# A change to a kernel

A Trainium2 kernel in raw Bass. Each change is traced through the code before it is run; then its result is given, and at the end why.

## The kernel

This version passes the check below. Parts that the changes do not touch are left out, as marked.

~~~python
from contextlib import ExitStack
import concourse.bass as bass
from concourse import mybir
F32 = mybir.dt.float32
BF16 = mybir.dt.bfloat16
I32 = mybir.dt.int32
ALU = mybir.AluOpType
ACT = mybir.ActivationFunctionType
AX = mybir.AxisListType
P = 128
B, SQ, D = 64, 64, 128
SK = 128
H, DH = 16, 8
EPS = 1e-5
SCALE = DH ** -0.5
MASKED = -1000000000.0
NT = B * SQ // P
NU = 4
ROW = 2 * D + 2
VW = 32
def cross_attention(nc, rows, xres, ident, wts, slots, x, ctx_in, mask, Wq, bq, Wk, bk, Wv, bv, Wo, bo, ident_in, heads_in):
# ... lines 22 to 24 left out
    with ExitStack() as ctx:
        def sb(name, shape, dt=F32):
            return ctx.enter_context(nc.sbuf_tensor(name, shape, dt))
# ... lines 28 to 38 left out
        halfs = sb("halfs", [P, 1])
# ... lines 40 to 42 left out
        stats, aggr, veps, rstd = sb("stats", [P, 2, 6]), sb("aggr", [P, 2, 2]), sb("veps", [P, 2]), sb("rstd", [P, 2])
        xn = sb("xn", [P, 2, D])
        xt = sb("xt", [P, 2, 384])
# ... lines 46 to 54 left out
        S = [psum("S0"), psum("S1")]
# ... lines 56 to 70 left out
        def run(eng, step, tail):
            for i in range(3):
                step(i, i % 2)
            with eng.Fori(3, NT - 3, 2) as i:
                step(i, 1)
                step(i + 1, 0)
            for i in range(NT - 3, NT):
                step(i, i % 2)
            tail(NT)
        def from_(i, k):
            return not isinstance(i, int) or i >= k
        def has(i, k):
            return not isinstance(i, int) or i + k < NT
# ... lines 84 to 86 left out
        def _(sp):
            def load(i, p):
                sp.dma_start(xres[:, bass.ds(i, 1), :], x_t[bass.ds(i, 1)].rearrange("n p d -> p n d")).then_inc(tile_in[p], 16)
                sp.dma_start(cin[:, p], ctx_t[bass.ds(i, 1)].rearrange("n k b d -> k (n b) d")).then_inc(tile_in[p], 16)
                sp.dma_start(mki[0:1, p, :], mask_t[bass.ds(i, 1)].rearrange("n a c -> (n a) c")).then_inc(tile_in[p], 16)
# ... lines 92 to 96 left out
            with sp.Fori(2, NT - 1, 2) as i:
                for p in range(2):
                    sp.wait_ge(s["turned"], i + p - 1)
# ... lines 100 to 109 left out
        def _(pool):
            nc.gpsimd.memset(mki[:, :, :], 0).then_inc(ones_set, 1)
            nc.gpsimd.memset(halfs[:, :], -0.5).then_inc(ones_set, 1)
# ... lines 113 to 115 left out
            def power(i, p):
                pool.wait_ge(s["veps_ready"], i + 1)
                nc.gpsimd.tensor_tensor(rstd[:, p:p + 1], veps[:, p:p + 1], halfs[:, :], ALU.pow).then_inc(s["rstd_ready"], 1)
            def prepare(i, p):
                pool.wait_ge(tile_in[p], 48 * (half(i, p) + 1))
                if from_(i, 2):
                    pool.wait_ge(s["logits_ready"], NU * (i - 1))
                pool.wait_ge(s["stats_ready"], i + 1)
                pool.wait_ge(s["xn_ready"], i + 1)
                nc.gpsimd.tensor_tensor(xres[:, bass.ds(i, 1), :], xres[:, bass.ds(i, 1), :],
                                        bor[:, :].rearrange("p (n d) -> p n d", n=1), ALU.add).then_inc(s["residual_ready"], 1)
                nc.gpsimd.tensor_scalar(mkb[:, p, :], mki[:, p, :], MASKED, None, ALU.mult).then_inc(s["mask_ready"], 1)
            def spread(i, p):
                pool.wait_ge(s["q_out"], i + 1)
                if from_(i, 2):
                    pool.wait_ge(s["logits_ready"], NU * (i - 1))
                for b in range(2):
                    if b and from_(i, 1) and has(i, 1):
                        power(i + 1, 1 - p)
                    nc.gpsimd.tensor_tensor(
# ... lines 136 to 138 left out
                        ALU.mult).then_inc(s["q_spread"], 1)
# ... lines 140 to 147 left out
            nc.gpsimd.memset(wts["pad"][:, 2 * D:2 * D + 1].bitcast(I32), 1 << 20).then_inc(ones_set, 1)
# ... lines 149 to 157 left out
        def _(act):
# ... lines 159 to 172 left out
            def evacuate(i, u):
# ... lines 174 to 177 left out
                nc.scalar.activation(pts[:, u, :], PT[u % 2][:, :], ACT.Copy).then_inc(s["pt_out"], 1)
            def turned_out(i, p):
                act.wait_ge(s["turned"], i + 1)
                if from_(i, 2):
                    act.wait_ge(s["q_ready"], i - 1)
                nc.scalar.activation(xt[:, p, :], TB[:, 0:384], ACT.Copy).then_inc(s["turned_out"], 1)
            def k_out(i, p):
                act.wait_ge(s["kv_ready"], i + 1)
                if from_(i, 2):
                    act.wait_ge(s["logits_ready"], NU * (i - 1))
# ... lines 188 to 193 left out
            def ot_out(i):
                act.wait_ge(s["ot_ready"], i + 1)
                if from_(i, 1):
                    act.wait_ge(s["y_ready"], i)
                nc.scalar.activation(ot[:, :, :, :], KO[0:64, 256:512].rearrange("p (b t q) -> p t b q", b=2, t=2),
                                     ACT.Copy).then_inc(s["ot_out"], 1)
            def o_out(i):
# ... lines 201 to 203 left out
                nc.scalar.activation(osum[:, :], OB[:, :], ACT.Copy).then_inc(s["osum_ready"], 1)
            def step(i, p):
# ... lines 206 to 225 left out
            def tail(i):
                exp(i - 1, 3)
                evacuate(i - 1, 2)
                ot_out(i - 2)
                evacuate(i - 1, 3)
                o_out(i - 1)
                ot_out(i - 1)
# ... lines 233 to 237 left out
        def _(dve):
            def unit(i, u):
                n = NU * i + u
                lg = S[u % 2][:, :].rearrange("p (c k) -> p c k", k=SK)
                dve.wait_ge(s["logits_ready"], n + 1)
# ... lines 243 to 246 left out
                nc.vector.tensor_tensor(dif[:, u, :].rearrange("p (c k) -> p c k", k=SK), lg,
                                        mx[:, u % 2, :].rearrange("p (c a) -> p c a", a=1).broadcast_to([P, 4, SK]),
                                        ALU.subtract).then_inc(s["dif_ready"], 1)
            def norm(i, p):
                dve.wait_ge(tile_in[p], 48 * (half(i, p) + 1))
                xin = xres[:, bass.ds(i, 1), :]
                nc.vector.bn_stats(stats[:, p, :], xin.rearrange("p n d -> p (n d)")).then_inc(s["stats_ready"], 1)
                dve.wait_ge(s["stats_ready"], i + 1)
            def aggregate(i, p):
                nc.vector.bn_aggr(aggr[:, p, :], stats[:, p, :]).then_inc(s["aggr_ready"], 1)
                dve.wait_ge(s["aggr_ready"], i + 1)
                nc.vector.tensor_scalar(veps[:, p:p + 1], aggr[:, p, 1:2], EPS, None, ALU.add).then_inc(s["veps_ready"], 1)
            def scale(i, p):
                dve.wait_ge(s["rstd_ready"], i + 1)
                if from_(i, 2):
                    dve.wait_ge(s["turned"], i - 1)
                nc.vector.tensor_scalar(xn[:, p, :].rearrange("p (n d) -> p n d", n=1), xres[:, bass.ds(i, 1), :],
                                        aggr[:, p, 0:1], rstd[:, p:p + 1], ALU.subtract, ALU.mult).then_inc(s["xn_ready"], 1)
            def kv_out(i, p):
# ... lines 266 to 268 left out
                for b in range(2):
                    nc.vector.tensor_tensor(vx[:, p, b, :, 0:16],
                                            VY[:, P * b:P * b + P].rearrange("p (j w) -> p j w", j=8),
                                            bvr[:, :].rearrange("p (j w) -> p j w", j=8), ALU.add).then_inc(s["kv_out"], 1)
            def divide(i):
                dve.wait_ge(s["o_turned"], i + 1)
                if from_(i, 1):
                    dve.wait_ge(s["ot_ready"], i)
                nc.vector.reciprocal(rc[:, :].rearrange("p (b u j) -> p b u j", b=2, j=2), o_ps[:, :, :, :, 16]).then_inc(s["rc_ready"], 1)
                dve.wait_ge(s["rc_ready"], i + 1)
                for t in range(2):
                    r = slice(64 * t, 64 * t + 64)
                    for b in range(2):
                        nc.vector.tensor_tensor(on[r, b, :].rearrange("p (u j d) -> p u j d", u=NU, j=2), o_ps[r, b, :, :, 8 * t:8 * t + 8],
                                                rc[r, 8 * b:8 * b + 8].rearrange("p (u j a) -> p u j a", j=2, a=1).broadcast_to([64, NU, 2, 8]),
                                                ALU.mult).then_inc(s["on_ready"], 1)
            def add(i):
                dve.wait_ge(s["y_ready"], i + 1)
                dve.wait_ge(s["residual_ready"], i + 1)
                nc.vector.tensor_tensor(xres[:, bass.ds(i, 1), :], VY[:, 256:384].rearrange("p (n d) -> p n d", n=1),
                                        xres[:, bass.ds(i, 1), :], ALU.add).then_inc(s["x1_ready"], 1)
            def step(i, p):
# ... lines 291 to 306 left out
            def tail(i):
                add(i - 2)
                divide(i - 1)
                add(i - 1)
# ... lines 311 to 319 left out
        def _(pe):
            def logits(i, u, p):
# ... lines 322 to 337 left out
                last.then_inc(s["logits_ready"], 1)
# ... lines 339 to 346 left out
            def values(i, u, p):
# ... lines 348 to 351 left out
                if u == 0 and from_(i, 1):
                    pe.wait_ge(s["on_ready"], 4 * i)
# ... lines 354 to 364 left out
            def turn(i, p):
                pe.wait_ge(s["xn_ready"], i + 1)
# ... lines 367 to 371 left out
                nc.tensor.transpose(TB[:, 256:384], xn[:, p, :], ident[:, :]).then_inc(s["turned"], 1)
            def keys_values(i, p):
                pe.wait_ge(s["turned_out"], i + 1)
# ... lines 375 to 386 left out
            def queries(i, p):
                pe.wait_ge(s["turned_out"], i + 1)
                nc.tensor.matmul(TB[:, 384:512], wq[:, :], xt[:, p, 256:384], start=True, stop=True).then_inc(s["q_ready"], 1)
            def output_divided(i):
                pe.wait_ge(s["on_ready"], 4 * (i + 1))
                pe.wait_ge(s["k_out"], (i + 3) if has(i, 2) else NT)
            def turn_output(i):
                for b in range(2):
                    last = nc.tensor.transpose(KO[0:64, 256 + b * P:384 + b * P], on[:, b, :], ident[:, :])
                last.then_inc(s["ot_ready"], 1)
            def project(i):
                pe.wait_ge(s["ot_out"], i + 1)
                pe.wait_ge(s["kv_out"], 2 * (i + 4) if has(i, 3) else 2 * NT)
# ... lines 400 to 404 left out
                last.then_inc(s["y_ready"], 1)
            def step(i, p):
# ... lines 407 to 434 left out
            def tail(i):
                output_divided(i - 2)
                turn_prob(i - 1, 2)
                turn_output(i - 2)
                values(i - 1, 0, 1)
                values(i - 1, 1, 1)
                turn_prob(i - 1, 3)
                values(i - 1, 2, 1)
                project(i - 2)
                values(i - 1, 3, 1)
                turn_sums(i - 1)
                output_divided(i - 1)
                turn_output(i - 1)
                project(i - 1)
            pe.wait_ge(const_in, 16 * NCONST)
            pe.wait_ge(ones_set, 4)
            turn(0, 0)
# ... lines 452 to 458 stand in the diff
    with ExitStack() as ctx:
        def sb(name, shape, dt=F32):
            return ctx.enter_context(nc.sbuf_tensor(name, shape, dt))
        def psum(name):
# ... lines 463 to 465 left out
        xt = sb("g_xt", [D, NB, 512])
        xs = sb("g_xs", [D, 512])
        low = sb("g_low", [LR + 1, NB, 512])
        val = sb("g_val", [P, NB, T4, P])
        silu = sb("g_silu", [P, NB, 512])
# ... lines 471 to 476 stand in the diff
        qg, ki, am = (sb("g_" + n, [P, 2, 512]) for n in ("qg", "ki", "am"))
        gneg, gmag = sb("g_gneg", [P, 512]), sb("g_gmag", [P, 512])
        sq, on, og = sb("g_sq", [P, 512]), sb("g_on", [P, 512]), sb("g_og", [P, 512])
        ms, meps, rms = sb("g_ms", [P, 16]), sb("g_meps", [P, 16]), sb("g_rms", [P, 16])
        halfs = sb("g_halfs", [P, 16])
        Z, Q, K, A, O, T, U, V = (psum("g" + n) for n in "ZQKAOTUV")
        s = {n: sem("g_" + n) for n in (
            "set_up", "x_kept", "stats_ready", "aggr_ready", "veps_ready", "rstd_ready", "xn_ready", "turned", "turned_out", "low_ready",
# ... lines 485 to 491 stand in the diff
            for c in range(3):
                step(c)
            with eng.Fori(3, NB - 2, 1) as c:
                step(c)
            step(NB - 2)
            step(NB - 1)
            tail(NB)
        def from_(c, k):
            return c >= k if isinstance(c, int) else k <= 3
        def has(c, k):
            return c + k < NB if isinstance(c, int) else k <= 2
        def cols(t, c):
            return t[:, bass.ds(c, 1), :].rearrange("p a n -> p (a n)")
        @block.gpsimd
        def _(pool):
            nc.gpsimd.memset(halfs[:, :], -0.5).then_inc(s["set_up"], 1)
            nc.gpsimd.memset(low[:, :, :], 1.0).then_inc(s["set_up"], 1)
            nc.gpsimd.memset(am[:, :, :], 0.0).then_inc(s["set_up"], 1)
            nc.gpsimd.memset(reset[:, :], 1.0).then_inc(s["set_up"], 1)
            pool.wait_ge(s["set_up"], 4)
            nc.gpsimd.memset(reset[:, 0:512:SQ], 0.0).then_inc(s["set_up"], 3)
            def keep(c):
                pool.wait_ge(s["turned_out"], c + 1)
                nc.gpsimd.tensor_copy(cols(xt, c), xs[:, :]).then_inc(s["x_kept"], 1)
            def power(c):
                pool.wait_ge(s["veps_ready"], c + 1)
                nc.gpsimd.tensor_tensor(rstd[:, :], veps[:, :], halfs[:, 0:T4], ALU.pow).then_inc(s["rstd_ready"], 1)
            def total(n, par):
                pool.wait_ge(s["log_ready"], n + 1)
                nc.gpsimd.tensor_tensor(neg[:, par, :], neg[:, par, :], mag[:, par, :], ALU.add).then_inc(s["tot_ready"], 1)
            def gate_total(c):
                pool.wait_ge(s["glog_ready"], c + 1)
                nc.gpsimd.tensor_tensor(gneg[:, :], gneg[:, :], gmag[:, :], ALU.add).then_inc(s["gsum_ready"], 1)
# ... lines 525 to 549 stand in the diff
                act.wait_ge(s["turned"], c + 1)
                if from_(c, 1):
                    act.wait_ge(s["v_ready"], c)
                    act.wait_ge(s["x_kept"], c)
                nc.scalar.activation(xs[:, :], T[:, :], ACT.Copy).then_inc(s["turned_out"], 1)
            def low_out(c):
                act.wait_ge(s["low_ready"], c + 1)
                nc.scalar.activation(low[0:LR, bass.ds(c, 1), :].rearrange("p a n -> p (a n)"), T[0:LR, :], ACT.Copy).then_inc(s["low_out"], 1)
            def v_out(c):
                act.wait_ge(s["v_ready"], c + 1)
                nc.scalar.activation(val[:, bass.ds(c, 1), :, :].rearrange("p a t n -> p (a t n)"), V[:, :], ACT.Copy).then_inc(s["v_out"], 1)
            def front(n, par):
                act.wait_ge(s["z_ready"], n + 1)
                if not isinstance(n, int) or n >= 2:
                    act.wait_ge(s["cum_ready"], n - 1)
                nc.scalar.activation(neg[:, par, :], Z[:, :], ACT.Relu, scale=-1.0)
                nc.scalar.activation(mag[:, par, :], Z[:, :], ACT.Abs).then_inc(s["mag_ready"], 1)
                act.wait_ge(s["mag_ready"], n + 1)
                nc.scalar.activation(mag[:, par, :], mag[:, par, :], ACT.Exp, scale=-1.0).then_inc(s["exp_ready"], 1)
                act.wait_ge(s["exp_ready"], n + 1)
                nc.scalar.activation(mag[:, par, :], mag[:, par, :], ACT.Ln, bias=1.0).then_inc(s["log_ready"], 1)
# ... lines 571 to 589 left out
            def o_out(c):
                act.wait_ge(s["o_ready"], HG * (c + 1))
                if from_(c, 1):
                    act.wait_ge(s["ot_ready"], c)
                    act.wait_ge(s["ms_ready"], c)
                nc.scalar.activation(on[:, :], O[:, :], ACT.Copy).then_inc(s["o_out"], 1)
                act.wait_ge(s["o_out"], c + 1)
                nc.scalar.activation(sq[:, :], on[:, :], ACT.Square).then_inc(s["sq_ready"], 1)
            def step(c):
                for h in range(HG):
                    n = HG * c + h
                    if h == 1 and has(c, 1):
                        low_out(c + 1)
                    if h == 3 and has(c, 1):
                        v_out(c + 1)
                    if h < 3 or has(c, 1):
                        back(n + 1, (h + 1) % 2)
                    if h == 0 and has(c, 1):
# ... lines 608 to 619 stand in the diff
            gate_front(0)
            v_out(0)
            gate_sigmoid(0)
            front(1, 1)
            back(0, 0)
            front(2, 0)
            run(act, step, lambda c: o_out(c - 1))
        @block.vector
        def _(dve):
            def norm(c):
                for t in range(T4):
                    last = nc.vector.bn_stats(stats[:, t, :], xres[:, bass.ds(c * T4 + t, 1), :].rearrange("p n d -> p (n d)"))
                last.then_inc(s["stats_ready"], 1)
                dve.wait_ge(s["stats_ready"], c + 1)
            def aggregate(c):
                for t in range(T4):
                    last = nc.vector.bn_aggr(aggr[:, t, :], stats[:, t, :])
                last.then_inc(s["aggr_ready"], 1)
                dve.wait_ge(s["aggr_ready"], c + 1)
                nc.vector.tensor_scalar(veps[:, :], aggr[:, :, 1], EPS, None, ALU.add).then_inc(s["veps_ready"], 1)
            def unit(n, par, c):
# ... lines 641 to 644 left out
                nc.vector.scalar_tensor_tensor(out=qg[:, par, :], in0=Q[:, :], scalar=DK ** -0.5, in1=decay[:, par, :],
                                               op0=ALU.mult, op1=ALU.mult).then_inc(s["qg_ready"], 1)
# ... lines 647 to 652 left out
                nc.vector.tensor_tensor(ki[:, par, :], K[:, :], grow[:, par, :], ALU.mult).then_inc(s["ki_ready"], 1)
            def scan(n, par):
# ... lines 655 to 657 left out
                nc.vector.tensor_tensor_scan(cum[:, par, :], reset[:, :], neg[:, par, :], 0.0, ALU.mult, ALU.add).then_inc(s["cum_ready"], 1)
            def mask(n, par):
                for b in range(2):
                    r = slice(b * SQ, b * SQ + SQ)
                    nc.vector.copy_predicated(am[r, par, :].rearrange("p (t i) -> p t i", t=T4)[:, :, r],
                                              wts["causal"][r, :].rearrange("p (a i) -> p a i", a=1).broadcast_to([SQ, T4, SQ]),
                                              A[r, 0:T4 * SQ].rearrange("p (t i) -> p t i", t=T4)).then_inc(s["am_ready"], 1)
            def make_silu(c):
                dve.wait_ge(s["gsig_ready"], c + 1)
                nc.vector.tensor_tensor(cols(silu, c), T[:, :], gneg[:, :], ALU.mult).then_inc(s["silu_ready"], 1)
            def mean_square(c):
                dve.wait_ge(s["sq_ready"], c + 1)
                nc.vector.tensor_reduce(ms[:, :], sq[:, :].rearrange("p (a v) -> p a v", v=DV), AX.X, ALU.add).then_inc(s["ms_ready"], 1)
                dve.wait_ge(s["ms_ready"], c + 1)
                nc.vector.tensor_scalar(meps[:, :], ms[:, :], 1.0 / DV, EPS, ALU.mult, ALU.add).then_inc(s["meps_ready"], 1)
            def over_rms(c):
                dve.wait_ge(s["rms_ready"], c + 1)
                nc.vector.tensor_tensor(on[:, :].rearrange("p (a v) -> p a v", v=DV), on[:, :].rearrange("p (a v) -> p a v", v=DV),
                                        rms[:, :].rearrange("p (a b) -> p a b", b=1).broadcast_to([P, 16, DV]),
                                        ALU.mult).then_inc(s["on_ready"], 1)
            def gate(c):
                dve.wait_ge(s["ot_ready"], c + 1)
                dve.wait_ge(s["silu_ready"], c + 1)
                if from_(c, 1):
                    dve.wait_ge(s["y_ready"], c)
                nc.vector.scalar_tensor_tensor(out=og[:, :], in0=U[:, :], scalar=wts["gnw"][:, :], in1=cols(silu, c),
                                               op0=ALU.mult, op1=ALU.mult).then_inc(s["og_ready"], 1)
            def add(c):
# ... lines 686 to 691 stand in the diff
                    dve.wait_ge(s["turned"], c)
                for t in range(T4):
                    last = nc.vector.tensor_scalar(xn[:, t:t + 1, :], xres[:, bass.ds(c * T4 + t, 1), :],
                                                   aggr[:, t, 0:1], rstd[:, t:t + 1], ALU.subtract, ALU.mult)
                last.then_inc(s["xn_ready"], 1)
# ... lines 697 to 702 stand in the diff
                    if h > 0 or from_(c, 1):
                        mask(n - 1, (h + 1) % 2)
                    if h == 0 and from_(c, 2):
# ... lines 706 to 711 stand in the diff
                        aggregate(c + 2)
                    if h == 2:
                        if has(c, 2):
                            scale(c + 2)
# ... lines 716 to 721 stand in the diff
                            add(c - 2)
            def tail(c):
                dve.wait_ge(s["a_ready"], HG * c)
# ... lines 725 to 736 stand in the diff
                norm(c)
                aggregate(c)
                scale(c)
            make_silu(0)
            scan(0, 0)
            run(dve, step, tail)
        @block.tensor
        def _(pe):
            def turn(c):
                pe.wait_ge(s["xn_ready"], c + 1)
                if from_(c, 1):
                    pe.wait_ge(s["silu_ready"], c)
                for t in range(T4):
                    last = nc.tensor.transpose(T[:, t * P:t * P + P], xn[:, t, :], ident[:, :])
                last.then_inc(s["turned"], 1)
            def gate_low_rank(c):
                pe.wait_ge(s["turned_out"], c + 1)
                nc.tensor.matmul(T[0:LR, :], wts["wgk1"][:, :], xs[:, :], start=True, stop=True).then_inc(s["low_ready"], 1)
            def gate_values(c):
                pe.wait_ge(s["low_out"], c + 1)
                nc.tensor.matmul(T[:, :], wts["wg"][:, :], xs[:, :], start=True, stop=True).then_inc(s["gate_ready"], 1)
                if from_(c, 4) or not isinstance(c, int):
                    pe.wait_ge(s["x2_ready"], c - 3)
# ... lines 760 to 766 left out
            def queries(n, c, h):
# ... lines 768 to 771 left out
                nc.tensor.matmul(Q[:, :], wts["wq"][:, h * P:h * P + P], cols(xt, c), start=True, stop=True).then_inc(s["q_ready"], 1)
            def keys(n, c, h):
# ... lines 774 to 779 left out
                nc.tensor.matmul(K[:, :], wts["wk"][:, h * P:h * P + P], cols(xt, c), start=True, stop=True).then_inc(s["k_ready"], 1)
# ... lines 781 to 799 left out
            def turn_output(c):
                pe.wait_ge(s["on_ready"], c + 1)
                if from_(c, 1):
                    pe.wait_ge(s["og_ready"], c)
                for t in range(T4):
                    last = nc.tensor.transpose(U[:, t * P:t * P + P], on[:, t * P:t * P + P], ident[:, :])
                last.then_inc(s["ot_ready"], 1)
            def project(c):
                pe.wait_ge(s["og_ready"], c + 1)
                pe.wait_ge(s["v_out"], c + 4 if not isinstance(c, int) or c + 4 < NB else NB)
                if isinstance(c, int) and c >= NB - 2:
                    pe.wait_ge(s["x2_ready"], c)
                for t in range(T4):
                    last = nc.tensor.matmul(V[:, t * P:t * P + P], og[:, t * P:t * P + P], wts["wo"][:, :], start=True, stop=True)
                last.then_inc(s["y_ready"], 1)
            def step(c):
# ... lines 816 to 839 left out
            def tail(c):
                products(HG * c - 1, 1)
                outputs(HG * c - 2, 0, c - 1, 2)
                outputs(HG * c - 1, 1, c - 1, 3)
                turn_output(c - 2)
                project(c - 2)
                turn_output(c - 1)
                project(c - 1)
            pe.wait_ge(s["set_up"], NSET)
# ... lines 849 to 858 left out
            run(pe, step, tail)
def experts(nc, rows, xres, ident, wts, slots, out):
    NE, F = 8, 512
    NS = (B * SQ + NE * (P - 1)) // P
    FC = F // P
    DEEP = 6
    NB, T4 = NT // 4, 4
    out_rows = out.rearrange("b s d -> (b s) d")
    slot_rows = slots.rearrange("(n p) w -> n p w", p=P)
    with ExitStack() as ctx:
        def sb(name, shape, dt=F32):
            return ctx.enter_context(nc.sbuf_tensor(name, shape, dt))
        def psum(name):
# ... lines 872 to 880 stand in the diff
        cnt, inc = sb("e_cnt", [P, NE, NT]), sb("e_inc", [P, NE, NT])
        num, base = sb("e_num", [P, NE]), sb("e_base", [P, NE])
        numi = sb("e_numi", [P, NE], I32)
        ends, ones = sb("e_ends", [P, NE]), sb("e_ones", [P, NE])
        start = sb("e_start", [P, NT, NE])
        below = sb("e_below", [P, NS, NE])
        who, whoi = sb("e_who", [P, NS]), sb("e_whoi", [P, NS], I32)
        sx = sb("e_sx", [P, DEEP, ROW])
        sxt = sb("e_sxt", [D, 2, P])
        act_a, act_h, act_t = sb("e_a", [P, 2, F]), sb("e_h", [P, 2, F]), sb("e_t", [P, 2, FC, P])
        fin = sb("e_fin", [P, DEEP, D])
# ... lines 892 to 898 stand in the diff
        sx_in, stored = ([sem(f"e_{n}{b}") for b in range(DEEP)] for n in ("sx_in", "stored"))
        block = ctx.enter_context(nc.Block())
        def run(eng, step, tail):
            for j in range(DEEP):
                step(j, j, 0)
            with eng.Fori(1, (NS - 1) // DEEP, 1) as r:
                for b in range(DEEP):
                    step(r * DEEP + b, b, r)
            for j in range(NS - (NS - 1) % DEEP - 1, NS):
                step(j, j % DEEP, j // DEEP)
            tail(NS)
        def from_(j, k):
            return j >= k if isinstance(j, int) else True
        def has(j, k):
            return j + k < NS if isinstance(j, int) else True
        @block.sync
        def _(sp):
            def load(j, b, r):
                if from_(j, DEEP):
                    sp.wait_ge(stored[b], 16 * r)
                sp.dma_start(sx[:, b, :], slot_rows[bass.ds(j, 1)].rearrange("n p w -> (n p) w")).then_inc(sx_in[b], 16)
            sp.wait_ge(s["scattered"], 16 * NT)
# ... lines 921 to 935 stand in the diff
                nc.gpsimd.indirect_dma_start(out=slots, out_offset=bass.IndirectOffsetOnAxis(ap=posi[:, t:t + 1], axis=0),
                                             in_=rows[:, t, :], in_offset=None).then_inc(s["scattered"], 16)
            held = pool.alloc_register("last_token")
            pool.reg_mov(held, B * SQ - 1)
            last_token = pool.snap(held, min_val=0, max_val=B * SQ - 1)
            def store(j, b, r):
                pool.wait_ge(s["fin_ready"], j + 1)
                pool.sem_inc(s["passed"], 1)
                nc.gpsimd.indirect_dma_start(
                    out=out_rows, out_offset=bass.IndirectOffsetOnAxis(ap=sx[:, b, 2 * D:2 * D + 1].bitcast(I32), axis=0),
                    in_=fin[:, b, :], in_offset=None, bounds_check=last_token, oob_is_err=False).then_inc(stored[b], 16)
            def all_stored(j):
                for b in range(DEEP):
                    pool.wait_ge(stored[b], 16 * ((NS - b + DEEP - 1) // DEEP))
            run(pool, store, all_stored)
        @block.scalar
# ... lines 952 to 960 stand in the diff
            def turned_out(j, p):
                act.wait_ge(s["sx_turned"], j + 1)
                if from_(j, 2):
                    act.wait_ge(s["h_ready"], j - 1)
                nc.scalar.activation(sxt[:, p, :], XT[:, 0:P], ACT.Copy).then_inc(s["sx_out"], 1)
# ... lines 966 to 970 left out
            def at_out(j, p):
                act.wait_ge(s["at_ready"], j + 1)
                if from_(j, 2):
                    act.wait_ge(s["y_ready"], j - 1)
                nc.scalar.activation(act_t[:, p, :, :], AT[:, :].rearrange("p (c k) -> p c k", c=FC), ACT.Copy).then_inc(s["at_out"], 1)
            def step(j, b, r):
                p = b % 2
                if has(j, 1):
                    turned_out(j + 1, 1 - p)
                if from_(j, 1):
                    at_out(j - 1, 1 - p)
                silu(j, p)
            turned_out(0, 0)
# ... lines 984 to 1004 stand in the diff
                ins.then_inc(s["chain"], 1)
                dve.wait_ge(s["chain"], done[0])
# ... lines 1007 to 1012 stand in the diff
            then(nc.vector.tensor_reduce(mx[:, :], lg[:, :, :], AX.X, ALU.max))
            nc.vector.tensor_tensor(dif[:, :, :], lg[:, :, :], over(mx[:, :].rearrange("p (t a) -> p t a", a=1), [P, NT, NE]),
                                    ALU.subtract).then_inc(s["route"], 3)
            dve.wait_ge(s["route"], 3)
            then(nc.vector.scalar_tensor_tensor(out=eq[:, :, :], in0=dif[:, :, :], scalar=0.0,
                                                in1=over(wts["order"][:, :].rearrange("p (a e) -> p a e", a=1), [P, NT, NE]),
                                                op0=ALU.is_equal, op1=ALU.mult))
            then(nc.vector.tensor_reduce(first[:, :], eq[:, :, :], AX.X, ALU.min))
            nc.vector.tensor_tensor(hot[:, :, :], over(first[:, :].rearrange("p (t a) -> p t a", a=1), [P, NT, NE]),
                                    over(wts["order"][:, :].rearrange("p (a e) -> p a e", a=1), [P, NT, NE]),
                                    ALU.is_equal).then_inc(s["route"], 1)
            dve.wait_ge(s["exp_ready"], 1)
            then(nc.vector.tensor_reduce(ssum[:, :], ex[:, :, :], AX.X, ALU.add))
            then(nc.vector.reciprocal(rows[:, :, 2 * D + 1], ssum[:, :]))
            dve.wait_ge(s["ranks_ready"], 1)
            then(nc.vector.tensor_copy(cnt[:, :, :], LG[:, 256:512].rearrange("p (t e) -> p e t", e=NE)))
            then(nc.vector.tensor_tensor_scan(inc[:, :, :].rearrange("p e t -> p (e t)"), wts["again"][:, :],
                                              cnt[:, :, :].rearrange("p e t -> p (e t)"), 0.0, ALU.mult, ALU.add))
            then(nc.vector.tensor_scalar(numi[:, :], inc[:, :, NT - 1], float(P - 1), None, ALU.add))
            then(nc.vector.tensor_scalar(numi[:, :], numi[:, :], 7, None, ALU.arith_shift_right))
            then(nc.vector.tensor_copy(num[:, :], numi[:, :]))
            then(nc.vector.tensor_tensor_scan(ends[:, :], ones[:, :], num[:, :], 0.0, ALU.mult, ALU.add))
            then(nc.vector.tensor_tensor(base[:, :], ends[:, :], num[:, :], ALU.subtract))
# ... lines 1036 to 1045 left out
            nc.vector.tensor_scalar(whoi[:, :], who[:, :], float(NE - 1), None, ALU.min).then_inc(s["who_ready"], 1)
            def gate(j, p):
# ... lines 1048 to 1050 left out
                nc.vector.tensor_tensor(act_h[:, p, :], HG[p][:, :], act_a[:, p, :], ALU.mult).then_inc(s["act_ready"], 1)
            def finish(j, b, r):
                dve.wait_ge(s["y_ready"], j + 1)
# ... lines 1054 to 1056 left out
                nc.vector.scalar_tensor_tensor(out=fin[:, b, :], in0=Y[:, 0:D], scalar=sx[:, b, 2 * D + 1:2 * D + 2],
                                               in1=sx[:, b, D:2 * D], op0=ALU.mult, op1=ALU.add).then_inc(s["fin_ready"], 1)
            def step(j, b, r):
# ... lines 1060 to 1062 left out
            def tail(j):
                finish(j - 2, (NS - 2) % DEEP, (NS - 2) // DEEP)
                finish(j - 1, (NS - 1) % DEEP, (NS - 1) // DEEP)
            run(dve, step, tail)
        @block.tensor
        def _(pe):
# ... lines 1069 to 1084 stand in the diff
            nc.tensor.matmul(LG[:, 0:256], wts["before"][:, :], hot[:, :, :].rearrange("p t e -> p (t e)"), start=True, stop=True)
            nc.tensor.matmul(LG[:, 256:512], wts["all"][:, :], hot[:, :, :].rearrange("p t e -> p (t e)"),
                             start=True, stop=True).then_inc(s["ranks_ready"], 1)
            pe.wait_ge(s["who_ready"], 1)
            def turn(j, b, r):
# ... lines 1090 to 1092 left out
                nc.tensor.transpose(XT[:, 0:P], sx[:, b, 0:D], ident[:, :]).then_inc(s["sx_turned"], 1)
            def up(j, p):
                e = pe.value_load(whoi[0:1, bass.ds(j, 1)], min_val=0, max_val=NE - 1)
# ... lines 1096 to 1098 left out
                nc.tensor.matmul(HA[p][:, :], sxt[:, p, :], wts["w1"][:, bass.ds(e, 1), 0:F].rearrange("p a f -> p (a f)"),
                                 start=True, stop=True)
                nc.tensor.matmul(HG[p][:, :], sxt[:, p, :], wts["w1"][:, bass.ds(e, 1), F:2 * F].rearrange("p a f -> p (a f)"),
# ... lines 1102 to 1109 left out
            def down(j, p):
# ... lines 1111 to 1117 left out
                last.then_inc(s["y_ready"], 1)
            def step(j, b, r):
# ... lines 1120 to 1127 left out
            def tail(j):
                down(j - 2, (NS - 2) % 2)
                turn_act(j - 1, (NS - 1) % 2)
                down(j - 1, (NS - 1) % 2)
            turn(0, 0, 0)
            run(pe, step, tail)
def layer(nc, t, out):
    NE, F = 8, 512
    NS = (B * SQ + NE * (P - 1)) // P
    slots = nc.dram_tensor("slots", (NS * P, ROW), F32).ap()
    with ExitStack() as ctx:
        def sb(name, shape, dt=F32):
            return ctx.enter_context(nc.sbuf_tensor(name, shape, dt))
        rows = sb("rows", [P, NT, ROW])
        xres = rows[:, :, D:2 * D]
        ident = sb("ident", [P, P])
        wts = {"wq": sb("a_wq", [D, 512]), "wk": sb("a_wk", [D, 512]), "wv": sb("a_wv", [D, P]), "wg": sb("a_wg", [D, P]),
               "wo": sb("a_wo", [P, D]), "wgk1": sb("a_wgk1", [D, 16]), "wgk2": sb("a_wgk2", [17, 512]), "gnw": sb("a_gnw", [P, 1]),
               "causal": sb("causal", [P, SQ], I32), "w1": sb("w1", [D, NE, 2 * F]), "w2": sb("w2", [P, NE, F // P, D]),
               "rw": sb("rw", [D, NE]), "rb": sb("rb", [P, NE]), "order": sb("order", [P, NE]), "again": sb("again", [P, NE * NT]),
               "before": sb("before", [P, P]), "all": sb("all", [P, P]), "tiles": sb("tiles", [P, NS]),
# ... lines 1149 to 1156 left out
        wts["ffn_weights"] = [(wts["rw"][:, :], t["L0_ffn_router_w"]),
                              (wts["rb"][:, :], t["L0_ffn_router_b"].rearrange("(a n) -> a n", a=1).broadcast_to([P, NE]))]
        wts["ffn_weights"] += [(wts[k][:, :], t[k]) for k in ("order", "again", "before", "all", "tiles", "token")]
        wts["ffn_weights"] += [(wts["w1"][:, 2 * e:2 * e + 2, :], t["L0_ffn_w1"][2 * e:2 * e + 2].rearrange("e d f -> d e f"))
                               for e in range(NE // 2)]
        wts["ffn_weights"] += [(wts["w2"][:, 4 * e:4 * e + 4, :, :].rearrange("p e c n -> p (e c) n"),
                                t["L0_ffn_w2"][4 * e:4 * e + 4].rearrange("e (c p) n -> p (e c) n", p=P)) for e in range(NE // 4)]
        for n in ("attn_loaded", "ffn_loaded", "cleared"):
# ... lines 1165 to 1171 stand in the diff
    import concourse.bacc as bacc
    from concourse.bass_utils import run_bass_kernel_spmd as launch
    f = np.float32
    p, q, e = np.arange(P)[:, None], np.arange(P)[None, :], np.arange(8)[None, :]
    ns = (B * SQ + 8 * (P - 1)) // P
    arrays = {n: np.ascontiguousarray(a) for n, a in inputs.items()}
    arrays["ident"] = np.eye(P, dtype=f)
# ... lines 1179 to 1191 left out
    out = nc.dram_tensor("out_0_dram", (B, SQ, D), F32, kind="ExternalOutput").ap()
    layer(nc, t, out)
    return launch(nc, [feeds], core_ids=[0]).results[0]["out_0_dram"]
~~~

## The check

Each version is built for the chip and then run in the instruction-level simulator with its race detector on. The run must end, and the outputs must be finite and agree with the reference within bounds. A version can fail by a data race, a semaphore race, a deadlock, NaN or inf, wrong values, a read of memory that it has not written, or a refusal by the build. The simulator fills memory that was never written with NaN and refuses most reads of bytes that still belong to an earlier tile.

## Change 1, to the kernel above

~~~diff
--- before.py
+++ after.py
@@ -452,7 +452,7 @@
             keys_values(0, 0)
             queries(0, 0)
             run(pe, step, tail)
-def linear_attention(nc, xres, ident, wts):
+def linear_attention(nc, rows, xres, ident, wts):
     HG, DK, DV, LR = 4, 128, 32, 16
     NB = B * SQ // 512
     T4 = 512 // P
@@ -471,6 +471,8 @@
         stats, aggr = sb("g_stats", [P, T4, 6]), sb("g_aggr", [P, T4, 2])
         veps, rstd = sb("g_veps", [P, T4]), sb("g_rstd", [P, T4])
         xn = sb("g_xn", [P, T4, D])
+        n_stats, n_aggr = sb("n_stats", [P, T4, 6]), sb("n_aggr", [P, T4, 2])
+        n_veps, n_rstd = sb("n_veps", [P, T4]), sb("n_rstd", [P, T4])
         reset = sb("g_reset", [P, 512])
         neg, mag = (sb("g_" + n, [P, 2, 512]) for n in ("neg", "mag"))
         cum, grow, decay = (sb("g_" + n, [P, 2, 512]) for n in ("cum", "grow", "decay"))
@@ -485,7 +487,8 @@
             "low_out", "v_ready", "v_out", "gate_ready", "gmag_ready", "gexp_ready", "glog_ready", "gsum_ready", "gsig_ready",
             "silu_ready", "z_ready", "mag_ready", "exp_ready", "log_ready", "tot_ready", "cum_ready", "grow_ready",
             "decay_ready", "q_ready", "k_ready", "qg_ready", "ki_ready", "a_ready", "am_ready", "o_ready", "o_out", "sq_ready",
-            "ms_ready", "meps_ready", "rms_ready", "on_ready", "ot_ready", "og_ready", "y_ready", "x2_ready")}
+            "ms_ready", "meps_ready", "rms_ready", "on_ready", "ot_ready", "og_ready", "y_ready", "x2_ready",
+            "n_stats_ready", "n_aggr_ready", "n_veps_ready", "n_rstd_ready", "n_xn_ready")}
         NSET = 7
         block = ctx.enter_context(nc.Block())
         def run(eng, step, tail):
@@ -525,25 +528,35 @@
             def rms_power(c):
                 pool.wait_ge(s["meps_ready"], c + 1)
                 nc.gpsimd.tensor_tensor(rms[:, :], meps[:, :], halfs[:, :], ALU.pow).then_inc(s["rms_ready"], 1)
+            def next_power(c):
+                pool.wait_ge(s["n_veps_ready"], c + 1)
+                nc.gpsimd.tensor_tensor(n_rstd[:, :], n_veps[:, :], halfs[:, 0:T4], ALU.pow).then_inc(s["n_rstd_ready"], 1)
+            def tail(c):
+                next_power(c - 3)
+                rms_power(c - 1)
+                next_power(c - 2)
+                next_power(c - 1)
             def step(c):
                 for h in range(HG):
+                    if h == 2 and from_(c, 3):
+                        next_power(c - 3)
+                    if h == 2 and has(c, 1):
+                        gate_total(c + 1)
+                    if h == 0 or has(c, 1):
+                        total(HG * c + h + 3, (h + 1) % 2)
                     if h == 3 and from_(c, 1):
                         rms_power(c - 1)
-                    if h == 0 or has(c, 1):
-                        total(HG * c + h + 3, (h + 1) % 2)
                     if h == 0 and has(c, 1):
                         keep(c + 1)
                     if h == 1 and has(c, 2):
                         power(c + 2)
-                    if h == 2 and has(c, 1):
-                        gate_total(c + 1)
             power(0)
             power(1)
             keep(0)
             gate_total(0)
             for n in range(3):
                 total(n, n % 2)
-            run(pool, step, lambda c: rms_power(c - 1))
+            run(pool, step, tail)
         @block.scalar
         def _(act):
             def turned_out(c):
@@ -608,12 +621,12 @@
                         turned_out(c + 1)
                     if h == 2 and from_(c, 1):
                         o_out(c - 1)
-                    if h == 0 or has(c, 1):
-                        front(n + 3, (h + 1) % 2)
                     if h == 2 and has(c, 1):
                         gate_front(c + 1)
                     if h == 3 and has(c, 1):
                         gate_sigmoid(c + 1)
+                    if h == 0 or has(c, 1):
+                        front(n + 3, (h + 1) % 2)
             turned_out(0)
             low_out(0)
             front(0, 0)
@@ -686,6 +699,22 @@
                 dve.wait_ge(s["y_ready"], c + 1)
                 xb = xres[:, bass.ds(c * T4, T4), :]
                 nc.vector.tensor_tensor(xb, V[:, :].rearrange("p (t n) -> p t n", t=T4), xb, ALU.add).then_inc(s["x2_ready"], 1)
+            def next_norm(c):
+                for t in range(T4):
+                    last = nc.vector.bn_stats(n_stats[:, t, :], xres[:, bass.ds(c * T4 + t, 1), :].rearrange("p n d -> p (n d)"))
+                last.then_inc(s["n_stats_ready"], 1)
+            def next_aggregate(c):
+                for t in range(T4):
+                    last = nc.vector.bn_aggr(n_aggr[:, t, :], n_stats[:, t, :])
+                last.then_inc(s["n_aggr_ready"], 1)
+                dve.wait_ge(s["n_aggr_ready"], c + 1)
+                nc.vector.tensor_scalar(n_veps[:, :], n_aggr[:, :, 1], EPS, None, ALU.add).then_inc(s["n_veps_ready"], 1)
+            def next_scale(c):
+                dve.wait_ge(s["n_rstd_ready"], c + 1)
+                for t in range(T4):
+                    last = nc.vector.tensor_scalar(rows[:, bass.ds(c * T4 + t, 1), 0:D], xres[:, bass.ds(c * T4 + t, 1), :],
+                                                   n_aggr[:, t, 0:1], n_rstd[:, t:t + 1], ALU.subtract, ALU.mult)
+                last.then_inc(s["n_xn_ready"], 1)
             def scale(c):
                 dve.wait_ge(s["rstd_ready"], c + 1)
                 if from_(c, 1):
@@ -697,6 +726,10 @@
             def step(c):
                 for h in range(HG):
                     n = HG * c + h
+                    if h == 0 and from_(c, 3):
+                        dve.wait_ge(s["x2_ready"], c - 2)
+                    if h == 1 and from_(c, 3):
+                        dve.wait_ge(s["n_stats_ready"], c - 2)
                     if h < 3 or has(c, 1):
                         scan(n + 1, (h + 1) % 2)
                     unit(n, h % 2, c)
@@ -706,6 +739,10 @@
                         over_rms(c - 2)
                     if h == 2 and from_(c, 2):
                         gate(c - 2)
+                    if h == 0 and from_(c, 3):
+                        next_norm(c - 3)
+                    if h == 1 and from_(c, 3):
+                        next_aggregate(c - 3)
                     if h == 0 and has(c, 2):
                         norm(c + 2)
                     if h == 1 and has(c, 2):
@@ -716,6 +753,8 @@
                         if from_(c, 1):
                             mean_square(c - 1)
                     if h == 3:
+                        if from_(c, 3):
+                            next_scale(c - 3)
                         if has(c, 1):
                             make_silu(c + 1)
                         if from_(c, 2):
@@ -725,12 +764,27 @@
                 dve.wait_ge(s["o_ready"], HG * c - 2)
                 mask(HG * c - 1, 1)
                 over_rms(c - 2)
+                dve.wait_ge(s["x2_ready"], c - 2)
+                next_norm(c - 3)
+                dve.wait_ge(s["n_stats_ready"], c - 2)
+                next_aggregate(c - 3)
                 gate(c - 2)
                 mean_square(c - 1)
+                next_scale(c - 3)
                 add(c - 2)
                 over_rms(c - 1)
+                dve.wait_ge(s["x2_ready"], c - 1)
+                next_norm(c - 2)
+                dve.wait_ge(s["n_stats_ready"], c - 1)
+                next_aggregate(c - 2)
                 gate(c - 1)
+                next_scale(c - 2)
                 add(c - 1)
+                dve.wait_ge(s["x2_ready"], c)
+                next_norm(c - 1)
+                dve.wait_ge(s["n_stats_ready"], c)
+                next_aggregate(c - 1)
+                next_scale(c - 1)
             dve.wait_ge(s["set_up"], NSET)
             dve.wait_ge(wts["attn_loaded"], 16 * len(wts["attn_weights"]))
             for c in range(2):
@@ -872,9 +926,7 @@
             return ctx.enter_context(nc.psum_tensor(name, [P, 512], F32))
         def sem(name):
             return ctx.enter_context(nc.semaphore(name))
-        stats, aggr = sb("e_stats", [P, T4, 6]), sb("e_aggr", [P, T4, 2])
-        veps, rstd, halfs = sb("e_veps", [P, T4]), sb("e_rstd", [P, T4]), sb("e_halfs", [P, T4])
-        xt = sb("e_xt", [D, 512])
+        xt = sb("e_xt", [D, 2, 512])
         lg, dif, ex, eq, hot = (sb("e_" + n, [P, NT, NE]) for n in ("lg", "dif", "ex", "eq", "hot"))
         mx, ssum, first, pos = (sb("e_" + n, [P, NT]) for n in ("mx", "ssum", "first", "pos"))
         posi = sb("e_posi", [P, NT], I32)
@@ -892,7 +944,7 @@
         XT, AT, Y, LG = psum("eXT"), psum("eAT"), psum("eY"), psum("eLG")
         HA, HG = [psum("eHA0"), psum("eHA1")], [psum("eHG0"), psum("eHG1")]
         s = {n: sem("e_" + n) for n in (
-            "set_up", "stats_ready", "aggr_ready", "veps_ready", "rstd_ready", "xn_ready", "turned", "turned_out",
+            "set_up", "turned", "turned_out",
             "logits_ready", "route", "exp_ready", "ranks_ready", "chain", "sorted", "scattered", "rest_in", "who_ready",
             "sx_turned", "sx_out", "h_ready", "silu_ready", "act_ready", "at_ready", "at_out", "y_ready", "fin_ready",
             "passed")}
@@ -921,15 +973,10 @@
             run(sp, load, lambda j: None)
         @block.gpsimd
         def _(pool):
-            nc.gpsimd.memset(halfs[:, :], -0.5).then_inc(s["set_up"], 1)
             nc.gpsimd.memset(ones[:, :], 1.0).then_inc(s["set_up"], 1)
-            pool.wait_ge(s["set_up"], 2)
-            for c in range(NB):
-                pool.wait_ge(s["veps_ready"], c + 1)
-                nc.gpsimd.tensor_tensor(rstd[:, :], veps[:, :], halfs[:, :], ALU.pow).then_inc(s["rstd_ready"], 1)
             pool.wait_ge(wts["ffn_loaded"], 16 * len(wts["ffn_weights"]))
             nc.gpsimd.tensor_copy(rows[:, :, 2 * D:2 * D + 1].bitcast(I32).rearrange("p t a -> p (t a)"), wts["token"][:, :]).then_inc(s["set_up"], 1)
-            pool.wait_ge(s["set_up"], 3)
+            pool.wait_ge(s["set_up"], 2)
             pool.wait_ge(wts["cleared"], 16)
             pool.wait_ge(s["sorted"], 1)
             for t in range(NT):
@@ -952,9 +999,9 @@
         def _(act):
             for c in range(NB):
                 act.wait_ge(s["turned"], c + 1)
-                if c:
-                    act.wait_ge(s["logits_ready"], c)
-                nc.scalar.activation(xt[:, :], XT[:, :], ACT.Copy).then_inc(s["turned_out"], 1)
+                if c >= 2:
+                    act.wait_ge(s["logits_ready"], c - 1)
+                nc.scalar.activation(xt[:, c % 2, :], (XT, AT)[c % 2][:, :], ACT.Copy).then_inc(s["turned_out"], 1)
             act.wait_ge(s["route"], 3)
             nc.scalar.activation(ex[:, :, :], dif[:, :, :], ACT.Exp).then_inc(s["exp_ready"], 1)
             act.preload_act_table_set("silu_and_others")
@@ -984,21 +1031,6 @@
             run(act, step, lambda j: at_out(j - 1, (NS - 1) % 2))
         @block.vector
         def _(dve):
-            for c in range(NB):
-                for t in range(T4):
-                    last = nc.vector.bn_stats(stats[:, t, :], xres[:, c * T4 + t, :])
-                last.then_inc(s["stats_ready"], 1)
-                dve.wait_ge(s["stats_ready"], c + 1)
-                for t in range(T4):
-                    last = nc.vector.bn_aggr(aggr[:, t, :], stats[:, t, :])
-                last.then_inc(s["aggr_ready"], 1)
-                dve.wait_ge(s["aggr_ready"], c + 1)
-                nc.vector.tensor_scalar(veps[:, :], aggr[:, :, 1], EPS, None, ALU.add).then_inc(s["veps_ready"], 1)
-                dve.wait_ge(s["rstd_ready"], c + 1)
-                for t in range(T4):
-                    last = nc.vector.tensor_scalar(rows[:, c * T4 + t, 0:D], xres[:, c * T4 + t, :], aggr[:, t, 0:1],
-                                                   rstd[:, t:t + 1], ALU.subtract, ALU.mult)
-                last.then_inc(s["xn_ready"], 1)
             done = [0]
             def then(ins):
                 done[0] += 1
@@ -1007,6 +1039,7 @@
             def over(ap, shape):
                 return ap.broadcast_to(shape)
             dve.wait_ge(wts["ffn_loaded"], 16 * len(wts["ffn_weights"]))
+            dve.wait_ge(s["set_up"], 1)
             dve.wait_ge(s["logits_ready"], NB)
             then(nc.vector.tensor_tensor(lg[:, :, :], LG[:, 0:NT * NE].rearrange("p (t e) -> p t e", e=NE),
                                          over(wts["rb"][:, :].rearrange("p (a e) -> p a e", a=1), [P, NT, NE]), ALU.add))
@@ -1069,16 +1102,16 @@
             pe.wait_ge(wts["ffn_loaded"], 16 * len(wts["ffn_weights"]))
             for c in range(NB + 1):
                 if c < NB:
-                    pe.wait_ge(s["xn_ready"], c + 1)
-                    if c:
-                        pe.wait_ge(s["turned_out"], c)
+                    if c >= 2:
+                        pe.wait_ge(s["turned_out"], c - 1)
                     for t in range(T4):
-                        last = nc.tensor.transpose(XT[:, t * P:t * P + P], rows[:, c * T4 + t, 0:D], ident[:, :])
+                        last = nc.tensor.transpose((XT, AT)[c % 2][:, t * P:t * P + P], rows[:, c * T4 + t, 0:D], ident[:, :])
                     last.then_inc(s["turned"], 1)
-                if c < NB:
-                    pe.wait_ge(s["turned_out"], c + 1)
+                if c:
+                    pe.wait_ge(s["turned_out"], c)
                     for t in range(T4):
-                        last = nc.tensor.matmul(LG[:, (c * T4 + t) * NE:(c * T4 + t + 1) * NE], xt[:, t * P:t * P + P],
+                        tile = (c - 1) * T4 + t
+                        last = nc.tensor.matmul(LG[:, tile * NE:(tile + 1) * NE], xt[:, (c - 1) % 2, t * P:t * P + P],
                                                 wts["rw"][:, :], start=True, stop=True)
                     last.then_inc(s["logits_ready"], 1)
             pe.wait_ge(s["route"], 4)
@@ -1165,7 +1198,7 @@
             wts[n] = ctx.enter_context(nc.semaphore(n))
         cross_attention(nc, rows, xres, ident, wts, slots, t["x"], t["ctx_1024"], t["mask_Bx1x1xS2_ik0"],
                         *(t["L0_xattn_" + n] for n in ("Wq", "bq", "Wk", "bk", "Wv", "bv", "Wo", "bo")), t["ident"], t["heads"])
-        linear_attention(nc, xres, ident, wts)
+        linear_attention(nc, rows, xres, ident, wts)
         experts(nc, rows, xres, ident, wts, slots, out)
 def kernel(**inputs):
     import numpy as np
~~~

### Trace

**Step 1. The diff, in order.**
- `linear_attention` gains `rows`; the call in `layer` passes it.
- New SBUF: `n_stats`, `n_aggr`, `n_veps`, `n_rstd`. New semaphores: five `n_*_ready`.
- Pool: `next_power` added, a `tail` added, and `gate_total`, `total`, `rms_power` reordered inside a step.
- ACT: `front(n + 3)` moves behind `gate_front` and `gate_sigmoid`.
- DVE: `next_norm`, `next_aggregate`, `next_scale` in steps and tail. They read `xres` and write `rows[..., 0:D]`.
- `experts`: the norm is removed with its buffers and six semaphores; `xt` becomes `[D, 2, 512]`.
- `experts`: transposes alternate between banks XT and AT, the logits matmul lags by one, `set_up` counts to 2, and DVE waits `set_up` 1.

**Step 2. Space.** NT = 32, NB = 8, NS = 39. In bytes per partition, the printed layer tensors are: rows 33024, ident 512, wq and wk 4096, wv, wg and wo 1536, wgk1, wgk2, gnw and causal 2372, w1 32768, w2 16384, rw, rb and order 96, again 1024, before and all 1024, tiles 156. That makes 92992. `token` and `pad` are unprinted; one ROW for pad and 128 for token give about 94152.

Linear holds xt, low, val and silu 65536, xs 2048, statistics 160, xn 2048, reset 2048, the five paired buffers 20480, qg, ki and am 12288, gneg and gmag 4096, sq, on and og 6144, small 256: 115104. The sum is 209256, and 209416 with the new 160. The Trainium skill puts the usable size near 208 KiB, 212992. It fits on these figures, with the pad's size as the only loose term. `experts` grows by under 2 KiB and holds far less.

**Step 3. Can `next_norm` read `xres` too early?** `add(c-2)` stands at h = 3 of step c, so by step 3 h = 0 `x2_ready` is headed for 1, from `add(0)` in step 2. The wait is `c - 2` = 1, then `next_norm(0)`. At c = 5: wait 3, `add(2)` ran in step 4. At c = 7: wait 5, `add(4)` in step 6. The wait precedes the read, so the same-engine read after write is covered. With a register c, `from_` gives True for k = 3 and the loop runs 3 to 5, so the index `(c-3)*4+t` stays at 0 or more.

**Step 4. The statistics chain.** `next_norm(c-3)` raises `n_stats_ready` to c-2; h = 1 opens with a wait for c-2. `next_aggregate(c-3)` waits `n_aggr_ready` c-2 before reading `n_aggr`, then raises `n_veps_ready` to c-2. Pool's `next_power(c-3)` waits exactly that and raises `n_rstd_ready` to c-2, which `next_scale(c-3)` waits at h = 3.

Is single buffering safe? `n_veps` is rewritten by DVE only after it waited `n_rstd_ready` for the previous block, so Pool has read it. `n_rstd` is rewritten by Pool after `n_veps_ready` from a DVE instruction queued behind the previous `next_scale`. The skill calls VectorE's queue strict FIFO, so that read is over. `n_aggr` and `n_stats` are reused by the same queue behind their readers, with semaphore waits in between. `halfs[:, 0:T4]` was set before Pool's wait for `set_up` 4. No GpSimd operand is in PSUM.

**Step 5. Do the queues lock in the middle, c = 4?** Pool: h = 0 total(19), keep(5); h = 1 total(20), power(6); h = 2 next_power(1), gate_total(5), total(21); h = 3 total(22), rms_power(3). ACT: h = 2 back(19), o_out(3), gate_front(5), front(21); h = 3 v_out(5), back(20), gate_sigmoid(5), front(22).

next_power(1) needs DVE h = 1, which rests on scan(18), from total(18) of Pool's step 3. gate_total(5) needs gate_front(5), which no longer waits behind front(21); Pool likewise takes gate_total before total(21), so the two orders match. gate_sigmoid(5) needs gate_total(5), already ahead on Pool. front(22) waits `cum_ready` 21, scan(20), the first item of DVE h = 3, which needs total(20). total(22) then runs. rms_power(3) needs mean_square(3) at DVE h = 2; its user over_rms(3) is in step 5. No cycle among these.

PE's step order is left out. Printed, `gate_values(5)` waits `low_out` from ACT h = 1, ahead of `gate_front`. A PE order that placed it behind a matmul needing front(21) is not shown.

**Step 6. DVE h = 3 and the ends.** `next_scale(1)` sits before `make_silu(5)`; its input does not depend on silu. In step 7 Pool does total(31), next_power(4), rms_power(6).

Tail, c = 8. DVE: over_rms(6); wait x2 6, given by add(5) in step 7; next_norm(5), next_aggregate(5), gate(6), mean_square(7), next_scale(5). Pool: next_power(5), rms_power(7), next_power(6), next_power(7). next_scale(5) takes count 6; add(6) makes x2 7; over_rms(7) takes rms 8; next_norm(6) waits 7; next_aggregate(6); gate(7) takes turn_output(7), which needs only over_rms(7); next_scale(6) takes count 7. PE's project(7) waits x2 7, already given. add(7) makes 8, and the last block's chain ends at count 8. All eight blocks of `rows[..., 0:D]` get written.

**Step 7. Who guards `rows[..., 0:D]` for `experts`?** `n_xn_ready` has no waiter, and PE no longer waits `xn_ready`. For PE's reads of blocks 6 and 7 the only ordering is the end of linear's `nc.Block()`. The old code let Pool memset `halfs`, in space that linear's ExitStack had released, with no wait, and linear's last `x2_ready` increment to 8 had no waiter either. PE's reads of blocks 6 and 7 need a block boundary that joins and completes all engines. The builder's code for it is not printed.

**Step 8. PE and ACT in `experts`.** c = 0: transposes into XT, `turned` 1. c = 1: AT, `turned` 2, wait `turned_out` 1, matmul tiles 0–3 from `xt[:, 0]`, `logits_ready` 1. c = 2: wait `turned_out` 1 before rewriting XT; ACT waits `logits_ready` 1 before rewriting `xt[:, 0]`. c = 7: wait 6 before AT; then 7 and tiles 24–27. c = 8: wait 8, tiles 28–31, columns up to 256, `logits_ready` 8. PE and ACT never share a bank unsynchronised, and both banks are free after count 8.

**Step 9. `set_up`.** Pool's memset of `ones` gives 1, the token copy 2; Pool waits 2. Can DVE's wait for 1 be met by the copy first? Each Q7 core serves instructions in order and completion needs all eight, so the memset counts first. The wait replaces the order lost with the norm chain and covers `ones` in the scan. The token column and columns 0:D are disjoint. No printed wait keeps 3.

**Step 10. Weighing.** No fault was found. The riskiest new access is PE's transpose of `rows[..., 0:D]`; linear's block end closes it, with `next_scale(7)` as the last write. What stays uncertain is PE's unprinted order in linear and the tight space. The forecast is a pass.

Verdict before the run: it passes the check (chance of passing: 88 in 100).

### Result

The version passed the check.

## Why change 1 passed

A near version failed with a data race:

~~~text
RaceCondition: Single-core race (core 0)
READ(e_ones) without proper synchronization with prior op WRITE(e_ones) which is Pool instruction #249, but this READ is only synchronized with Pool instructions through #248.
Prior Instruction I-4270 :  PL Memset out=[dt.float32@e_ones_set:[[8, 128], [1, 8]]] mode=Const constant=1065353216  update:S[e_set_up]++1
[cut]
~~~

From that version to this one:

~~~diff
--- before.py
+++ after.py
@@ -1040,4 +1040,5 @@
                 return ap.broadcast_to(shape)
             dve.wait_ge(wts["ffn_loaded"], 16 * len(wts["ffn_weights"]))
+            dve.wait_ge(s["set_up"], 1)
             dve.wait_ge(s["logits_ready"], NB)
             then(nc.vector.tensor_tensor(lg[:, :, :], LG[:, 0:NT * NE].rearrange("p (t e) -> p t e", e=NE),
~~~

The weakest place is `ones` in `experts`. Pool writes it with `nc.gpsimd.memset(ones[:, :], 1.0).then_inc(s["set_up"], 1)`, and DVE reads it in `tensor_tensor_scan(ends[:, :], ones[:, :], num[:, :], ...)`.

In the old kernel DVE's norm loop ordered the two. Pool waited `set_up` 2 before its `rstd` work, and DVE waited `rstd_ready` before going on. The change deletes that loop. None of DVE's other printed waits before the scan descends from the memset: `ffn_loaded` counts DMAs, `logits_ready` and `ranks_ready` come from PE, `exp_ready` from ACT, `route` and `chain` from DVE itself.

The passing version adds `dve.wait_ge(s["set_up"], 1)`. The near version differs by that line alone. Its message says the write of `e_ones` is Pool instruction #249, while the read is synchronized with Pool only through #248. The memset is named as I-4270; the reader is cut off and is likely that scan.

The count 1 means the memset, since the token copy, the other printed increment of `set_up`, follows it on Pool. The rule, from the message and the code, is that a cross-engine read needs a wait descending from its writer, or a block boundary between the two that joins and completes all engines; the skill pages likewise say that engines synchronize only through semaphores.

The trace in hindsight. The forecast was right, and step 9 decided it: it named the lost norm chain and the wait that covers `ones`. Step 10 ranked the transpose of `rows` riskiest, yet the near run failed on `ones`.

Two steps hold false words. Step 1 says "six semaphores" are removed; the list loses five: `stats_ready`, `aggr_ready`, `veps_ready`, `rstd_ready`, `xn_ready`. Step 6 says turn_output(7) "needs only over_rms(7)"; it also waits `og_ready` 7, given by `gate(6)`, earlier on DVE, so nothing locks.

Step 2 rested on guessed sizes for `pad` and `token`, step 5 on PE's unprinted step, step 7 on the unprinted block end. The pass settles these for the build and simulator only; a chip run is not run.

To carry over. When a change deletes a stage whose waits ran between two engines, list every buffer that those waits also ordered, here the constant `ones`, and find for each remaining reader a wait that descends from the writer, or a block boundary between the two.
